# A change to a kernel

A Trainium2 kernel in raw Bass. Each change is traced through the code before it is run; then its result is given, and at the end why.

## The inputs

From the reference program:

~~~python
kernel_name = 'mk_xattn_ffn_d4_seqx_r8_6b7468'
~~~

The reference program's inputs, by name, type and shape:

~~~text
x: float32 [16, 256, 128]
ctx_1024: float32 [16, 64, 128]
mask_Bx1xSxS2_ik1: int32 [16, 1, 256, 64]
L0_xattn_Wq: float32 [128, 1024]
L0_xattn_Wk: float32 [128, 1024]
L0_xattn_Wv: float32 [128, 1024]
L0_xattn_Wo: float32 [1024, 128]
L0_xattn_bo: float32 [128]
L0_ffn_ln_g: float32 [128]
L0_ffn_ln_b: float32 [128]
L0_ffn_bn_g: float32 [128]
L0_ffn_bn_b: float32 [128]
L0_ffn_bn_mean: float32 [128]
L0_ffn_bn_var: float32 [128]
L0_ffn_Wr: float32 [128, 8]
L0_ffn_br: float32 [8]
L0_ffn_W_down: float32 [8, 128, 64]
L0_ffn_b_down: float32 [8, 64]
L0_ffn_W_up: float32 [8, 64, 128]
L0_ffn_b_up: float32 [8, 128]
L1_xattn_w_proj: float32 [128, 128]
L1_xattn_b_proj: float32 [128]
L1_ffn_gate_w: float32 [8, 128]
L1_ffn_gate_b: float32 [8]
L1_ffn_w1: float32 [8, 128, 176]
L1_ffn_b1: float32 [8, 176]
L1_ffn_w3: float32 [8, 128, 176]
L1_ffn_b3: float32 [8, 176]
L1_ffn_w2: float32 [8, 176, 128]
L1_ffn_b2: float32 [8, 128]
L1_ffn_sw1: float32 [128, 176]
L1_ffn_sb1: float32 [176]
L1_ffn_sw3: float32 [128, 176]
L1_ffn_sb3: float32 [176]
L1_ffn_sw2: float32 [176, 128]
L1_ffn_sb2: float32 [128]
L2_xattn_wq: float32 [128, 128]
L2_xattn_wk: float32 [128, 128]
L2_xattn_wv: float32 [128, 128]
L2_xattn_wo: float32 [128, 128]
L2_xattn_bo: float32 [128]
L2_ffn_sim_matrix: float32 [128, 16]
L2_ffn_gates: float32 [16]
L2_ffn_q_proj: float32 [16, 128, 128]
L2_ffn_k_proj: float32 [16, 128, 128]
L2_ffn_v_proj: float32 [16, 128, 128]
L2_ffn_o_proj: float32 [16, 128, 128]
L3_xattn_Wq: float32 [128, 128]
L3_xattn_bq: float32 [128]
L3_xattn_Wk: float32 [128, 128]
L3_xattn_bk: float32 [128]
L3_xattn_Wv: float32 [128, 128]
L3_xattn_bv: float32 [128]
L3_xattn_Wo: float32 [128, 128]
L3_xattn_bo: float32 [128]
L3_ffn_w_gate: float32 [384, 128]
L3_ffn_w_up: float32 [384, 128]
L3_ffn_w_down: float32 [128, 384]
~~~

## The kernel

This version passes the check below. Parts that the changes do not touch are left out, as marked.

~~~python
from contextlib import ExitStack
import concourse.bass as bass
from concourse import mybir
F32 = mybir.dt.float32
BF16 = mybir.dt.bfloat16
F32R = mybir.dt.float32r
I32 = mybir.dt.int32
ALU = mybir.AluOpType
ACT = mybir.ActivationFunctionType
AX = mybir.AxisListType
N_SUBLAYERS = 8
P = 128
B, S, SC = 16, 256, 64
TILES = B * S // P
# ... lines 15 to 35 left out
        self.sem, self.base = sem, Signal.PRIME
    def at(self, n):
        return n + self.base
class Steps:
    def __init__(self, eng, sig, i, per_iteration):
        self.eng, self.sig, self.i, self.n, self.k = eng, sig, i, per_iteration, 0
    def done(self, instruction):
        self.k += 1
        instruction.then_inc(self.sig.sem, 1)
        self.eng.wait_ge(self.sig.sem, self.sig.at(self.i * self.n + self.k))
    def end(self):
        assert self.k == self.n, (self.k, self.n)
class Program:
# ... lines 49 to 54 left out
    def end_block(self, counts):
        for name, n in counts.items():
            self.named[name].base += n
SIGNALS = [
    "ln_var", "ln_rstd", "ln_out", "ln_T", "xT_ready", "bias_added", "x_added",
    "ctx_ready", "kv_proj", "kv_ready", "khat_ready", "q_proj", "q_ready", "mask_ready",
    "scores", "shifted", "shifted_T", "probs", "heads_out", "heads_norm", "heads_T", "headsT_ready", "attn_proj",
    "dve_steps", "pool_steps", "act_steps", "ahead", "split", "up_scaled", "up_ready", "ctx_high", "ctx_split", "n_split", "q_split", "k_split", "khat_first", "x_split", "x_high", "x_loaded", "weights_qk", "inputs", "out_stored",
    "z_ready", "gate_logits", "gate_exp", "gate_ready", "gate_T", "gate_parts",
    "hidden", "hidden_b", "hidden_ready", "ffn_out", "ffn_outT", "ffn_outT_ready", "gate_bcast", "hidden_mul", "hidden_act",
# ... lines 65 to 71 stand in the diff
    for dst, src in pairs:
        eng.dma_start(dst, src).then_inc(signal.sem, 16)
def buffers(nc, ctx, tag):
    def sb(name, shape, dt=F32):
        return ctx.enter_context(nc.sbuf_tensor(f"{name}_{tag}", shape, dt))
    return sb
class Ahead:
    def __init__(self, tensors, loads, copies=(), splits=()):
        self.tensors, self.loads, self.copies, self.splits = tensors, loads, tuple(copies), tuple(splits)
# ... lines 81 to 83 left out
    def start(self, pr, sp):
        load(sp, pr.sig("ahead"), self.loads)
    def convert(self, pr, act):
        act.wait_ge(pr.sig("ahead").sem, pr.sig("ahead").at(16 * len(self.loads)))
        for dst, src in self.copies:
            pr.nc.scalar.activation(dst, src, ACT.Copy)
    def split(self, pr, pool):
        if self.splits:
            pool.wait_ge(pr.sig("ahead").sem, pr.sig("ahead").at(16 * len(self.loads)))
        for k, (raw, hi, lo) in enumerate(self.splits):
            pr.nc.gpsimd.tensor_copy(hi, raw).then_inc(pr.sig("split").sem, 1)
            pool.wait_ge(pr.sig("split").sem, pr.sig("split").at(k + 1))
            pr.nc.gpsimd.tensor_tensor(lo, raw, hi, ALU.subtract)
    @property
    def counts(self):
        return dict(ahead=16 * len(self.loads), split=len(self.splits))
def ln_buffers(sb):
    return dict(stats=sb("stats", [P, TPI, 6]), mv=sb("mv", [P, 4, TPI]), mean=sb("mean", [P, TPI]),
                vareps=sb("vareps", [P, TPI]), rstd=sb("rstd", [P, TPI]))
LN_STEPS = 3
def layernorm_vector(pr, dve, steps, i, w, x4, xn):
# ... lines 105 to 111 left out
    steps.done(nc.vector.tensor_tensor(mv[:, 1, :], st[:, :, 1], st[:, :, 4], ALU.subtract))
    nc.vector.tensor_scalar(w["mean"][:], mv[:, 0, :], 0.5, None, ALU.mult)
    steps.done(nc.vector.scalar_tensor_tensor(mv[:, 3, :], mv[:, 1, :], 0.25, mv[:, 1, :], ALU.mult, ALU.mult))
    nc.vector.scalar_tensor_tensor(w["vareps"][:], mv[:, 2, :], 1.0 / P, mv[:, 3, :], ALU.mult, ALU.add)\
        .then_inc(pr.sig("ln_var").sem, 1)
def layernorm_apply(pr, dve, w, x4, xn):
    for c in range(TPI):
        ins = pr.nc.vector.tensor_scalar(xn[:, c, :], x4[:, c, :], w["mean"][:, c:c + 1], w["rstd"][:, c:c + 1],
                                         ALU.subtract, ALU.mult)
    return ins
def layernorm_pool(pr, pool, n, w):
    pool.wait_ge(pr.sig("ln_var").sem, pr.sig("ln_var").at(n))
    pr.nc.gpsimd.tensor_tensor(w["rstd"][:], w["vareps"][:], w["mhalf"][:, 0:TPI], ALU.pow).then_inc(pr.sig("ln_rstd").sem, 1)
# ... lines 125 to 128 left out
def all_ln_buffers(sb):
    return dict(stats=sb("stats", [P, TILES, 6]), mv=sb("mv", [P, 4, TILES]), mean=sb("mean", [P, TILES]),
                vareps=sb("vareps", [P, TILES]), rstd=sb("rstd", [P, TILES]), mhalf=sb("mhalf32", [P, TILES]))
def all_ln_vector(pr, dve, done, w, x_sb, k=1):
# ... lines 133 to 139 left out
    done(nc.vector.tensor_tensor(mv[:, 1, :], st[:, :, 1], st[:, :, 4], ALU.subtract))
    nc.vector.tensor_scalar(w["mean"][:], mv[:, 0, :], 0.5, None, ALU.mult)
    done(nc.vector.scalar_tensor_tensor(mv[:, 3, :], mv[:, 1, :], 0.25, mv[:, 1, :], ALU.mult, ALU.mult))
    nc.vector.scalar_tensor_tensor(w["vareps"][:], mv[:, 2, :], 1.0 / P, mv[:, 3, :], ALU.mult, ALU.add)\
        .then_inc(pr.sig("ln_var").sem, 1)
# ... lines 145 to 151 left out
def all_rstd(pr, pool, w, k):
    pool.wait_ge(pr.sig("ln_var").sem, pr.sig("ln_var").at(k))
    for part in range(RSTD_PARTS):
        c = slice(part * RSTD_TILES, (part + 1) * RSTD_TILES)
        pr.nc.gpsimd.tensor_tensor(w["rstd"][:, c], w["vareps"][:, c], w["mhalf"][:, c], ALU.pow)\
            .then_inc(pr.sig("ln_rstd").sem, 1)
def wait_rstd(pr, dve, n, k=1):
    if n % RSTD_TILES == 0:
        dve.wait_ge(pr.sig("ln_rstd").sem, pr.sig("ln_rstd").at((k - 1) * RSTD_PARTS + n // RSTD_TILES + 1))
N_INPUTS = 16 * 5
def wide_attention(pr, x_sb, common, wt, ahead, st6):
    nc, s = pr.nc, pr.sig
    T4 = TPI * P
    with ExitStack() as ctx:
        def sb(name, shape, dt=F32):
            return ctx.enter_context(nc.sbuf_tensor(f"{name}_a0", shape, dt))
# ... lines 168 to 183 left out
        psF = ctx.enter_context(nc.psum_tensor("psF_a0", [P, T4], F32))
        block = ctx.enter_context(nc.Block())
        BODY = 2 * TPI
        def run_bodies(eng, step):
            for g in range(BODY):
                step(g // TPI, g, g)
            with eng.Fori(1, ITERS // 2 - 1) as i:
# ... lines 191 to 197 left out
        def unit_bank(index):
            if isinstance(index, int) and index < len(FIRST_UNITS):
                return (psT[:, 0:T4], index - 1) if index % 2 else (psF[:], index - 1)
            return psF[:], index
# ... lines 202 to 216 left out
        def _(sp):
            ahead.start(pr, sp)
        @block.gpsimd
        def _(pool):
            all_ln_pool(pr, pool, w)
            def copies(j, q):
# ... lines 223 to 227 left out
                nc.gpsimd.tensor_tensor(flat_l, flat, flat_h, ALU.subtract).then_inc(s("ctx_split").sem, 1)
            def bias(j):
                pool.wait_ge(s("ln_out").sem, s("ln_out").at(j + 1))
# ... lines 231 to 236 left out
            bias(0)
            bias(1)
            with pool.Fori(1, ITERS // 2) as i:
                for q in range(2):
# ... lines 241 to 243 left out
                    bias(j)
        @block.scalar
        def _(act):
            for k, m in enumerate((mk, nh)):
                for par in range(2):
                    act.wait_ge(s("q_proj").sem, s("q_proj").at(2 * k + par + 1))
                    nc.scalar.activation(m[:, par::2, :], psS[par][:].rearrange("p (h d) -> p h d", h=PAIRS), ACT.Copy)\
                        .then_inc(s("q_ready").sem, 1)
# ... lines 252 to 269 left out
            def exp(n, g):
                act.wait_ge(s("shifted").sem, s("shifted").at(n + 1))
                nc.scalar.activation(e[:, g % 4, :], e[:, g % 4, :], ACT.Exp, scale=float(SC) ** -0.5).then_inc(s("probs").sem, 1)
# ... lines 273 to 276 left out
            def step(j, n, g):
                todo = [(units_before(j, g % TPI) + k, u) for k, u in enumerate(units(j, g))]
# ... lines 279 to 285 left out
            for index, u in enumerate(FIRST_UNITS):
# ... lines 287 to 291 left out
            ahead.convert(pr, act)
        @block.tensor
        def _(pe):
            for k, (left, right) in enumerate(((wkT, wqT), (wvT, wo))):
                ready = s(("weights_qk", "inputs")[k])
                pe.wait_ge(ready.sem, ready.at((32, N_INPUTS)[k]))
                for par in range(2):
                    if k:
                        pe.wait_ge(s("q_ready").sem, s("q_ready").at(par + 1))
# ... lines 301 to 304 left out
            def unit(index, kind, j, q, u):
                bank, before = unit_bank(index)
                pe.wait_ge(s("front_ready").sem, s("front_ready").at(before))
                if kind == "x":
                    pe.wait_ge(s("ln_out").sem, s("ln_out").at(j + 1))
# ... lines 310 to 315 left out
                else:
                    v = u % 4
                    pe.wait_ge(s("ctx_split").sem, s("ctx_split").at(j + 1))
                    for m, (c_part, n_part) in enumerate(((cbl, nh), (cbh, nl), (cbh, nh))):
# ... lines 320 to 341 left out
            def step(j, n, g):
                todo = [(units_before(j, g % TPI) + k, u) for k, u in enumerate(units(j, g))]
# ... lines 344 to 356 left out
            pe.wait_ge(s("q_ready").sem, s("q_ready").at(4))
            for index, u in enumerate(FIRST_UNITS):
# ... lines 359 to 370 left out
        def _(dve):
# ... lines 372 to 375 left out
            def normalised_x(j, before):
                dve.wait_ge(s("front_out").sem, s("front_out").at(before))
                for c in range(TPI):
                    n = j * TPI + c
                    ins = nc.vector.tensor_scalar(xn[:, c, :], x_sb[:, bass.ds(n, 1), :].rearrange("p a d -> p (a d)"),
                                                  w["mean"][:, bass.ds(n, 1)], w["rstd"][:, bass.ds(n, 1)], ALU.subtract, ALU.mult)
                ins.then_inc(s("ln_out").sem, 1)
# ... lines 383 to 386 left out
            def shift(n, g):
                dve.wait_ge(s("maxed").sem, s("maxed").at(n + 1))
                dve.wait_ge(s("probs_T").sem, s("probs_T").at(n - 3))
                nc.vector.tensor_tensor(by_head(e[:, g % 4, :]), by_head(psS[g % 2][:]),
                                        smax[:, g % 2, :].unsqueeze(2).broadcast_to([P, H, SC]), ALU.subtract)\
                    .then_inc(s("shifted").sem, 1)
            def sums(n, g):
                dve.wait_ge(s("probs").sem, s("probs").at(n + 1))
# ... lines 395 to 428 left out
            dve.wait_ge(s("ln_rstd").sem, s("ln_rstd").at(1))
            normalised_x(0, 0)
            for par in range(2):
                dve.wait_ge(s("q_ready").sem, s("q_ready").at(3 + par))
                nc.vector.tensor_tensor(nl[:, par::2, :], psS[par][:].rearrange("p (h d) -> p h d", h=PAIRS), nh[:, par::2, :],
                                        ALU.subtract).then_inc(s("n_split").sem, 1)
# ... lines 435 to 440 left out
            dve.wait_ge(s("ln_rstd").sem, s("ln_rstd").at(RSTD_PARTS))
            run_bodies(dve, step)
            add(TILES - 1)
    n4, n1 = ITERS * TPI, ITERS
    pr.end_block(dict(**ahead.counts, x_loaded=16, weights_qk=32, inputs=N_INPUTS, ln_var=1, ln_rstd=RSTD_PARTS, stats_ready=1, pool_steps=1, dve_steps=2, ctx_ready=n1, ctx_high=n1, ctx_split=n1, n_split=2, ln_out=n1,
                      bias_added=n1, front_out=PER_ITER * n1, front_ready=PER_ITER * n1, q_proj=4, q_ready=4, scores=n4, maxed=n4,
                      shifted=n4, probs=n4, summed=n4, sums_inverted=n4, normed=n4, probs_T=n4, pT_ready=n4, attn_proj=n4,
                      x_added=n4))
def narrow_attention_weights(nc, ctx, dram, layer):
    sb = buffers(nc, ctx, f"a{layer}w")
    ws, cols, bo = sb("ws", [P, 4, P]), sb("cols", [P, 3]), sb("bo", [P, P])
    return Ahead({f"ws{layer}": ws, f"cols{layer}": cols, f"bo{layer}": bo},
                 [(ws[:], dram[f"L{layer}_w4"]), (cols[:], dram[f"L{layer}_cols"]),
                  (bo[:], dram[f"L{layer}_bo"].partition_broadcast(P))])
GROUPS = 4
GF = P // GROUPS
GK = 4 * SC
ST = BPI * P
MAXROW = 3 * GF
def narrow_attention(pr, x_sb, common, dram, layer, wt, ahead):
# ... lines 461 to 464 left out
    with ExitStack() as ctx:
        def sb(name, shape, dt=F32):
            return ctx.enter_context(nc.sbuf_tensor(f"{name}_a{layer}", shape, dt))
        w = dict(common)
        ident, ctxT, sel, ones = common["ident"], common["ctxT"], common["sel"], common["ones32"]
        ws, cols, bo = (wt[f"{k}{layer}"] for k in ("ws", "cols", "bo"))
# ... lines 471 to 477 left out
        qh, ql = sb("qh", [P, T4], F32R), sb("ql", [P, T4], F32R)
# ... lines 479 to 481 left out
        probs = sb("probs", [P, 2, GROUPS, 2, ST])
        heads = sb("heads", [P, 2, ST])
        w.update(ln_buffers(sb))
        psX = [ctx.enter_context(nc.psum_tensor(f"psX{c}_a{layer}", [P, T4], F32)) for c in range(2)]
        psY = [ctx.enter_context(nc.psum_tensor(f"psY{c}_a{layer}", [P, T4], F32)) for c in range(2)]
        psV = ctx.enter_context(nc.psum_tensor(f"psV_a{layer}", [P, T4], F32))
        psT = ctx.enter_context(nc.psum_tensor(f"psT_a{layer}", [P, T4], F32))
# ... lines 489 to 494 stand in the diff
            def load_mask(j):
                sp.wait_ge(s("mask_ready").sem, s("mask_ready").at(j))
                sp.dma_start(maskf[:, 0, :], dram["mask"][:, j, :]).then_inc(s("wraw").sem, 16)
                sp.dma_start(maskf[:, 1, :], dram["maskT"][:, j, :]).then_inc(s("wraw").sem, 16)
            def stack(j):
                if j >= 2:
# ... lines 501 to 515 stand in the diff
        @block.gpsimd
        def _(pool):
            nc.gpsimd.memset(mP[:], 0.0).then_inc(s("mP_zeroed").sem, 1)
            nc.gpsimd.memset(vs[:], 0.0).then_inc(s("v_zeroed").sem, 1)
            def add_bias(j):
                pool.wait_ge(s("ln_out").sem, s("ln_out").at(j + 1))
                if layer == 3 and not j:
# ... lines 523 to 529 left out
            ahead.split(pr, pool)
        @block.scalar
        def _(act):
            def keys_high(k):
                act.wait_ge(s("k_proj").sem, s("k_proj").at(k + 1))
                nc.scalar.activation(kh[:, k * T4:(k + 1) * T4], psY[k][:], ACT.Identity, bias=cols[:, 1:2])\
                    .then_inc(s("k_high").sem, 1)
            def front_x(j):
                act.wait_ge(s("ln_T").sem, s("ln_T").at(j + 1))
# ... lines 539 to 548 stand in the diff
                    act.wait_ge(s("heads_out").sem, s("heads_out").at(2 * (j - 1)))
                for b in range(BPI):
                    v = psF[:, b * P:(b + 1) * P].rearrange("p (g e a d) -> p g e a d", e=2, a=2, d=dv)
                    for e in range(2):
                        for a in range(2):
                            r, col = slice(a * SC, (a + 1) * SC), e * 2 * dv + a * dv
                            ins = nc.scalar.activation(vs[r, j % 2, b, e::2, col:col + dv], v[r, :, e, a, :], ACT.Copy)
                ins.then_inc(s("v_ready").sem, 1)
            def front_k(j, heads_of):
                act.wait_ge(s("k_spread").sem, s("k_spread").at(j + 1))
# ... lines 559 to 561 left out
                for h in heads_of:
                    ins = nc.scalar.activation(ks[0:MAXROW, j % 2, :, :, h * SC:(h + 1) * SC], src, ACT.Copy,
                                               scale=common["rowmask"][0:MAXROW, h:h + 1])
                    ins.then_inc(s("k_ready").sem, 1)
            def max_rows(b):
                act.wait_ge(s("max_T").sem, s("max_T").at(b + 1))
                j, p = b // 2, b % 2
                nc.scalar.activation(xs[MAXROW:P, j % 2, :, p * ST:(p + 1) * ST],
                                     psT[MAXROW:P, ST:2 * ST].unsqueeze(1).broadcast_to([P - MAXROW, GROUPS, ST]), ACT.Copy)\
                    .then_inc(s("max_ready").sem, 1)
            def exp(b, g):
# ... lines 573 to 578 stand in the diff
                keys_high(k)
            if layer == 3:
                nc.scalar.activation(xT[:, 0:P], ident[:], ACT.Identity, bias=cols[:, 2:3], scale=0.0).then_inc(s("bv_ready").sem, 1)
                act.wait_ge(s("bv_proj").sem, s("bv_proj").at(1))
            def maxima_off(q, b):
                nc.scalar.activation(ks[MAXROW:P, q, b, :, :], probs[MAXROW:P, 0, :, 0, :], ACT.Copy)\
                    .then_inc(s("kmax_ready").sem, 1)
# ... lines 586 to 589 left out
            act.wait_ge(s("kmax").sem, s("kmax").at(16))
            maxima_off(0, 0)
            front_q(1)
            act.wait_ge(s("v_zeroed").sem, s("v_zeroed").at(1))
# ... lines 594 to 615 left out
            ahead.convert(pr, act)
        @block.tensor
        def _(pe):
            ctx3 = ctxT[:].rearrange("p (b k) -> p b k", b=B)
            def keys(k):
                nc.tensor.matmul(psY[k][:], wk, ctx3[:, 8 * k:8 * k + 8, 0:SC], start=True, stop=True).then_inc(s("k_proj").sem, 1)
            def front_x(j):
                pe.wait_ge(s("ln_out").sem, s("ln_out").at(j + 1))
                for c in range(TPI):
                    ins = nc.tensor.transpose(psF[:, c * P:(c + 1) * P], xn[:, c, :], ident[:])
                ins.then_inc(s("ln_T").sem, 1)
            def front_q(j):
                pe.wait_ge(s("xT_ready").sem, s("xT_ready").at(j + 1))
                nc.tensor.matmul(psF[:], wq, xT[:], start=True, stop=True).then_inc(s("q_proj").sem, 1)
            def front_v(j):
                for b in range(BPI):
                    ins = nc.tensor.matmul(psF[:, b * P:(b + 1) * P], ctx3[:, 2 * j + b, :], wv, start=True, stop=True)
                ins.then_inc(s("v_proj").sem, 1)
            def front_k(j):
                for g in range(GROUPS):
                    for m, part in enumerate((kh, kl)):
                        ins = nc.tensor.matmul(psP[:, g * P:(g + 1) * P], sel[:, 4 * m + g, :], part[:, j * P:(j + 1) * P],
                                               start=m == 0, stop=m == 1)
                ins.then_inc(s("k_spread").sem, 1)
            def scores(b, h):
# ... lines 641 to 644 left out
                    nc.tensor.matmul(psY[h % 2][:], common["identb"][:],
                                     maskb[:, j % 2, 0, (2 * p + c) * SC:(2 * p + c + 1) * SC].unsqueeze(1).broadcast_to([P, 8, SC]),
                                     start=True, stop=False)
                for e in range(2):
                    g = 2 * (h % 2) + e
                    t = p * ST + c * P
                    ins = nc.tensor.matmul(psY[h % 2][:, e * GK:(e + 1) * GK], xs[0:MAXROW, j % 2, g, t:t + P],
# ... lines 652 to 658 stand in the diff
            def max_T(b):
                pe.wait_ge(s("maxed").sem, s("maxed").at(4 * b + 4))
                pe.wait_ge(s("x_added").sem, s("x_added").at(max(0, b - 2)))
                if b:
                    pe.wait_ge(s("max_ready").sem, s("max_ready").at(b))
                for c in range(2):
                    ins = nc.tensor.transpose(psT[:, ST + c * P:ST + (c + 1) * P], mP[:, b % 2, c, :], ident[:])
                ins.then_inc(s("max_T").sem, 1)
            def scores_T(b, g):
                j, p = b // 2, b % 2
                pe.wait_ge(s("max_ready").sem, s("max_ready").at(b + 1))
                pe.wait_ge(s("probs").sem, s("probs").at(max(0, 4 * b + g - 1)))
# ... lines 671 to 677 left out
            def heads_out(b, part):
                j, p = b // 2, b % 2
                pe.wait_ge(s("probs").sem, s("probs").at(4 * b + 4))
# ... lines 681 to 683 left out
                for e in range(2):
                    for g in range(GROUPS):
                        left = ones[:, e, :] if part else vs[:, j % 2, p, 2 * g + e, :]
                        ins = nc.tensor.matmul(psV[GF * g:GF * g + GF, part * ST:(part + 1) * ST], left,
                                               probs[:, b % 2, g, e, :], start=e == 0, stop=e == 1)
                if part:
                    ins.then_inc(s("heads_out").sem, 1)
            def project(b):
                pe.wait_ge(s("heads_norm").sem, s("heads_norm").at(b + 1))
                pe.wait_ge(s("max_ready").sem, s("max_ready").at(min(B, b + 3)))
# ... lines 694 to 703 left out
            pe.wait_ge(s("k_split").sem, s("k_split").at(2))
# ... lines 705 to 710 left out
            pe.wait_ge(s("k_ready").sem, s("k_ready").at(4))
# ... lines 712 to 720 left out
            max_T(0)
            pe.wait_ge(s("kmax_ready").sem, s("kmax_ready").at(4))
            for b in range(B):
# ... lines 724 to 747 left out
                if more:
                    max_T(b + 1)
# ... lines 750 to 757 left out
                if p and j + 2 < ITERS:
                    pe.wait_ge(s("k_ready").sem, s("k_ready").at(4 * j + 8))
                    front_k(j + 2)
            project(B - 2)
            for part in range(2):
                heads_out(B - 1, part)
# ... lines 764 to 766 left out
        def _(dve):
# ... lines 768 to 777 left out
            def front_xn(j):
                dve.wait_ge(s("ln_rstd").sem, s("ln_rstd").at(j + 1))
                dve.wait_ge(s("ln_T").sem, s("ln_T").at(j))
                layernorm_apply(pr, dve, w, tile4(x_sb, j), xn).then_inc(s("ln_out").sem, 1)
            def keys_low(k):
                dve.wait_ge(s("k_high").sem, s("k_high").at(k + 1))
                c = slice(k * T4, (k + 1) * T4)
                nc.vector.scalar_tensor_tensor(kl[:, c], psY[k][:], cols[:, 1:2], kh[:, c], ALU.add, ALU.subtract)\
# ... lines 786 to 795 stand in the diff
                if b >= 2:
                    dve.wait_ge(s("max_T").sem, s("max_T").at(b - 1))
                col = MAXROW + 8 * (h % 2)
                nc.vector.tensor_reduce(mP[:, b % 2, h // 2, col:col + 8], psY[h % 2][:].rearrange("p (h k) -> p h k", h=8),
                                        axis=AX.X, op=ALU.max).then_inc(s("maxed").sem, 1)
            def normalise(b):
                dve.wait_ge(s("heads_out").sem, s("heads_out").at(b + 1))
# ... lines 803 to 825 left out
            dve.wait_ge(s("mP_zeroed").sem, s("mP_zeroed").at(1))
# ... lines 827 to 844 left out
                if not p and j + 3 < ITERS:
                    front_ln(j + 3)
                if p and j + 3 < ITERS:
                    front_xn(j + 3)
                if masked and not p and j + 1 < ITERS:
                    front_mask(j + 1)
            add(B - 2)
# ... lines 852 to 858 stand in the diff
    if masked:
        counts.update(mask_ready=n1, wraw=32 * n1)
    if layer == 3:
        counts.update(bv_ready=2, bv_proj=1)
    pr.end_block(counts)
def first_max(nc, steps, src, onehot, top, scratch, desc):
    shape = list(src.shape)
# ... lines 866 to 871 left out
def three_parts(nc, steps, src, parts, hi, rest, mid, n):
    steps.done(nc.vector.tensor_copy(hi, src))
    nc.vector.tensor_copy(parts[:, :, 0:n], hi)
    steps.done(nc.vector.tensor_tensor(rest, src, hi, ALU.subtract))
    steps.done(nc.vector.tensor_copy(mid, rest))
    nc.vector.tensor_copy(parts[:, :, n:2 * n], mid)
    return nc.vector.tensor_tensor(parts[:, :, 2 * n:3 * n], rest, mid, ALU.subtract)
def layer0_ffn_weights(nc, ctx, dram):
    sb = buffers(nc, ctx, "f0w")
    E = L0_E
    t = dict(wd=sb("wd", [P, E * WD]), wu=sb("wu", [WD, E * P]), wr=sb("wr", [P, E]), br=sb("br", [P, E]),
             cols=sb("cols", [P, 6]), desc=sb("desc", [P, E]), st=sb("st", [P, TILES, 6]))
    return Ahead(t, [(t["wd"][:], dram["F0_wd"]), (t["wu"][:], dram["F0_wu"]), (t["wr"][:], dram["F0_wr"]),
                     (t["cols"][:], dram["F0_cols"]),
                     (t["br"][:], dram["F0_br"].partition_broadcast(P)), (t["desc"][:], dram["desc8"].partition_broadcast(P))])
def layer0_ffn(pr, x_sb, common, wt):
    nc, s = pr.nc, pr.sig
    E, HID = L0_E, L0_H
    T4 = TPI * P
    with ExitStack() as ctx:
        def sb(name, shape, dt=F32):
            return ctx.enter_context(nc.sbuf_tensor(f"{name}_f0", shape, dt))
        ident = common["ident"]
        wd, wu, wr, br, cols, desc, st6 = (wt[k] for k in ("wd", "wu", "wr", "br", "cols", "desc", "st"))
# ... lines 896 to 901 left out
        which = sb("which", [P, B], I32)
# ... lines 903 to 911 left out
        def _(pool):
# ... lines 913 to 916 left out
            pool.wait_ge(s("ln_var").sem, s("ln_var").at(1))
            for part in range(RSTD_PARTS):
                c = slice(part * RSTD_TILES, (part + 1) * RSTD_TILES)
                nc.gpsimd.tensor_tensor(rstd[:, c], arg[:, c], mhalf[:, c], ALU.pow).then_inc(s("ln_rstd").sem, 1)
            nc.gpsimd.memset(ones[:], 1.0).then_inc(s("pool_steps").sem, 1)
        @block.scalar
        def _(act):
            nc.scalar.activation(bn[:, 0:1], cols[:, 0:1], ACT.Copy, bias=EPS).then_inc(s("act_steps").sem, 1)
            for b in range(B):
                act.wait_ge(s("ln_T").sem, s("ln_T").at(b // BPI + 1))
                nc.scalar.activation(zT[:, b * S:(b + 1) * S], psT[b // BPI % 2][:, b % BPI * S:(b % BPI + 1) * S], ACT.Identity,
                                     scale=cols[:, 4:5], bias=cols[:, 5:6], accum_out=zs[:, b:b + 1]).then_inc(s("z_ready").sem, 1)
            act.wait_ge(s("gate_logits").sem, s("gate_logits").at(2))
            nc.scalar.activation(ex[:], lg[:], ACT.Exp).then_inc(s("gate_exp").sem, 1)
            for b in range(B):
                act.wait_ge(s("ffn_out").sem, s("ffn_out").at(b - DEEP + 1))
                act.wait_ge(s("hidden").sem, s("hidden").at(b + 1))
                nc.scalar.activation(hT[0:HID, b % DEEP, :], psH[b % DEEP][0:HID, 0:S], ACT.Relu, bias=wsel[0:HID, b, HID:WD])\
                    .then_inc(s("hidden_ready").sem, 1)
        @block.tensor
        def _(pe):
            for i in range(ITERS):
                pe.wait_ge(s("ln_out").sem, s("ln_out").at(i + 1))
# ... lines 940 to 968 left out
        def _(dve):
# ... lines 970 to 975 left out
            st.done(nc.vector.tensor_tensor(mv[:, 1, :], st6[:, :, 1], st6[:, :, 4], ALU.subtract))
            nc.vector.tensor_scalar(mean[:], mv[:, 0, :], 0.5, None, ALU.mult)
            st.done(nc.vector.scalar_tensor_tensor(mv[:, 3, :], mv[:, 1, :], 0.25 * (1.0 + EPS), mv[:, 1, :], ALU.mult, ALU.mult))
            nc.vector.scalar_tensor_tensor(arg[:], mv[:, 2, :], (1.0 + EPS) / P, mv[:, 3, :], ALU.mult, ALU.add)\
                .then_inc(s("ln_var").sem, 1)
            for n in range(TILES):
                wait_rstd(pr, dve, n)
                ins = nc.vector.tensor_scalar(xn[:, n, :], x_sb[:, n, :], mean[:, n:n + 1], rstd[:, n:n + 1],
                                              ALU.subtract, ALU.mult)
                if n % TPI == TPI - 1:
                    ins.then_inc(s("ln_out").sem, 1)
            nc.vector.memset(hT[HID:WD, :, :], 1.0).then_inc(s("ones_row").sem, 1)
            dve.wait_ge(s("pool_steps").sem, s("pool_steps").at(2))
            st.done(nc.vector.tensor_tensor(bn[:, 1:2], bn[:, 1:2], cols[:, 1:2], ALU.mult))
            nc.vector.tensor_scalar(bn[:, 2:3], bn[:, 1:2], 1.0 / S, None, ALU.mult)
            st.done(nc.vector.tensor_tensor(bn[:, 3:4], bn[:, 1:2], cols[:, 3:4], ALU.mult))
            st.done(nc.vector.tensor_tensor(bn[:, 3:4], cols[:, 2:3], bn[:, 3:4], ALU.subtract))
# ... lines 993 to 1001 left out
            nc.vector.tensor_tensor(lg[:], lg[:], top[:].unsqueeze(2).broadcast_to(full), ALU.subtract)\
# ... lines 1003 to 1023 left out
    pr.end_block(dict(act_steps=1, pool_steps=3, ones_row=1, dve_steps=NST, ln_var=1, ln_rstd=RSTD_PARTS, maxed=1,
                      ln_out=ITERS, ln_T=ITERS, z_ready=B, scaled=1, gate_logits=2, gate_exp=1, gate_ready=2 * B,
                      hidden=B, hidden_ready=B, ffn_out=B, x_added=B))
def layer1_ffn_weights(nc, ctx, dram):
    sb = buffers(nc, ctx, "f1w")
    E, NE, CH = L1_E, L1_E + 1, L1_CH
    t = dict(w1=sb("w1", [P, L1_ALL]), w3=sb("w3", [P, L1_ALL]), w2=sb("w2", [P, CH, P]), cols=sb("cols", [P, 2 * CH]),
# ... lines 1031 to 1034 left out
    return Ahead(t, [(t["gw"][:], dram["F1_gw"]), (t["gb"][:], dram["F1_gb"].partition_broadcast(P)),
                     (t["desc"][:], dram["desc8"].partition_broadcast(P)), (t["cols"][:], dram["F1_cols"]),
# ... lines 1037 to 1039 left out
def layer1_ffn(pr, x_sb, common, wt):
    nc, s = pr.nc, pr.sig
    E, NE, CH = L1_E, L1_E + 1, L1_CH
    T4 = TPI * P
    with ExitStack() as ctx:
        def sb(name, shape, dt=F32):
            return ctx.enter_context(nc.sbuf_tensor(f"{name}_f1", shape, dt))
        w = dict(common)
        ident = common["ident"]
        w1h, w1l, w3h, w3l, w2, cols, gw, gb, desc, b2, selb = (wt[k] for k in ("w1h", "w1l", "w3h", "w3l", "w2", "cols", "gw", "gb", "desc", "b2", "selb"))
# ... lines 1050 to 1068 left out
        def run_bodies(eng, body):
            body(0, True, False)
            with eng.Fori(1, ITERS // 2 - 1) as i:
# ... lines 1072 to 1080 left out
        def _(act):
# ... lines 1082 to 1092 left out
            def bias(n, g):
                r = slice(0, rows[g % CH])
                act.wait_ge(s("hidden").sem, s("hidden").at(n + 1))
                nc.scalar.activation(t3[r, g % 2, :], psU[g % 2][r, 1, :], ACT.Identity, bias=cols[r, CH + g % CH:CH + g % CH + 1])\
# ... lines 1097 to 1105 left out
            def body(i, first, last):
                for p in range(2):
                    j = 2 * i + p
                    for k in range(CH):
                        g = p * CH + k
                        bias(i * BODY + g, g)
# ... lines 1112 to 1129 left out
        def _(pe):
            pe.wait_ge(s("pool_steps").sem, s("pool_steps").at(2))
            def front_x(j):
                pe.wait_ge(s("ln_out").sem, s("ln_out").at(j + 1))
# ... lines 1134 to 1146 left out
            def up(n, g):
# ... lines 1148 to 1150 left out
                for half, hi, lo in ((1, w3h, w3l), (0, w1h, w1l)):
                    for m, (wt_part, x_part) in enumerate(((lo, xh), (hi, xl), (hi, xh))):
                        ins = nc.tensor.matmul(psU[g % 2][r, half, :], wt_part[:, cs], x_part[:, q, :], start=m == 0, stop=m == 2)
# ... lines 1154 to 1212 left out
        def _(dve):
# ... lines 1214 to 1223 left out
            def front_xn(j):
                dve.wait_ge(s("ln_rstd").sem, s("ln_rstd").at(j + 1))
                layernorm_apply(pr, dve, w, tile4(x_sb, j), xn).then_inc(s("ln_out").sem, 1)
            def front_split(j, q):
                dve.wait_ge(s("xT_ready").sem, s("xT_ready").at(j + 1))
                nc.vector.tensor_tensor(xl[:, q, :], xT[:, q, :], xh[:, q, :], ALU.subtract).then_inc(s("x_split").sem, 1)
            def front_shift(j, steps):
# ... lines 1231 to 1233 left out
                nc.vector.tensor_tensor(lg[:], lps, top[:].unsqueeze(2).broadcast_to(g4), ALU.subtract)\
# ... lines 1235 to 1251 left out
            def multiply(n, g):
# ... lines 1253 to 1255 left out
                nc.vector.scalar_tensor_tensor(g_[r, g % 2, :], psU[g % 2][r, 0, :], cols[r, k:k + 1], t3[r, g % 2, :],
# ... lines 1257 to 1307 left out
    n1, n4 = ITERS, ITERS * TPI
    pr.end_block(dict(pool_steps=2, x_split=n1, dve_steps=NST * n1, ln_var=n1, ln_rstd=n1, ln_out=n1, ln_T=n1, xT_ready=n1,
                      gate_logits=2 * n1, gate_exp=n1, gate_ready=n1, gate_T=n1, gate_parts=n1, hidden=n1 * CH, hidden_b=n1 * CH,
                      hidden_mul=n1 * CH, hidden_act=n1 * CH, hidden_ready=n1 * CH, gate_bcast=n1 * CH, ffn_out=n1, ffn_outT=n1,
                      ffn_outT_ready=n1, x_added=n4))
def layer2_ffn_weights(nc, ctx, dram):
    sb = buffers(nc, ctx, "f2w")
    E = L2_E
    t = {k: sb(k, [P, E, P]) for k in ("wq", "wk", "wv", "wo")}
    t.update(sim=sb("sim", [P, E]), ones=sb("ones", [P, P]), sg=sb("sg", [P, E]), desc=sb("desc", [P, E]),
             tri32=sb("tri32", [P, P]), tri=sb("tri", [P, P], BF16), self32=sb("self32", [P, E * P]),
             selb=sb("selb", [P, E * P], BF16))
# ... lines 1320 to 1327 left out
def layer2_ffn(pr, x_sb, common, wt):
    nc, s = pr.nc, pr.sig
    E = L2_E
    T4 = TPI * P
    with ExitStack() as ctx:
        def sb(name, shape, dt=F32):
            return ctx.enter_context(nc.sbuf_tensor(f"{name}_f2", shape, dt))
        w = dict(common)
# ... lines 1336 to 1371 left out
        def run_mains(eng, main):
            main(0, 0)
            main(1, 1)
            with eng.Fori(1, ITERS // 2 - 1) as i:
# ... lines 1376 to 1409 left out
        def _(act):
            nc.scalar.activation(simsq[:], sim[:], ACT.Square).then_inc(s("act_steps").sem, 1)
            nc.scalar.activation(sg[:], sg[:], ACT.Exp, scale=-1.0).then_inc(s("act_steps").sem, 1)
            def front_squares(j):
                act.wait_ge(s("ln_out").sem, s("ln_out").at(j + 1))
# ... lines 1415 to 1432 left out
            def main(j, q):
# ... lines 1434 to 1447 left out
                for c in range(TPI):
                    nk = P * (c % 2 + 1)
                    act.wait_ge(s("maxed").sem, s("maxed").at(j * TPI + c + 1))
                    nc.scalar.activation(p[:, c, 0:nk], psA[c][:, 0:nk], ACT.Exp, bias=nmax[:, c:c + 1],
                                         accum_out=rs[:, c:c + 1]).then_inc(s("probs").sem, 1)
# ... lines 1453 to 1472 left out
        def _(pe):
# ... lines 1474 to 1477 left out
            def front_x(j):
                pe.wait_ge(s("ln_out").sem, s("ln_out").at(j + 1))
# ... lines 1480 to 1539 left out
            def main(j, q):
# ... lines 1541 to 1543 left out
                for e in range(E):
# ... lines 1545 to 1549 left out
                    if e == 0:
                        pe.wait_ge(s("scaled").sem, s("scaled").at(qn(j, 1)))
                        for n, w32 in enumerate((wq, wk, wv)):
                            ins = nc.tensor.matmul(psQKV[n][:], w32[:, e, :], xs[:, r, :], start=True, stop=False)
                    else:
                        pe.wait_ge(s("x_split").sem, s("x_split").at(split_no(j, e) + 1))
                        for n, (hi_w, lo_w) in enumerate(whl):
                            for m, (wp, xp) in enumerate(((lo_w, xsh), (hi_w, xsl), (hi_w, xsh))):
# ... lines 1558 to 1595 left out
        def _(dve):
# ... lines 1597 to 1614 left out
            def front_xn(j):
                dve.wait_ge(s("ln_rstd").sem, s("ln_rstd").at(j + 1))
                dve.wait_ge(s("ln_T").sem, s("ln_T").at(j))
                layernorm_apply(pr, dve, w, tile4(x_sb, j), xn).then_inc(s("ln_out").sem, 1)
# ... lines 1619 to 1621 left out
            def front_gate(j, steps):
# ... lines 1623 to 1626 left out
                steps.done(nc.vector.tensor_tensor(lg[:], lg[:], sg[:].unsqueeze(1).broadcast_to(g4), ALU.subtract))
# ... lines 1628 to 1636 left out
            def front_mask(steps):
                nc.vector.tensor_tensor(lg[:], gated[:], top[:].unsqueeze(2).broadcast_to(g4), ALU.subtract)\
# ... lines 1639 to 1656 left out
            def low_part(j, e):
                dve.wait_ge(s("x_high").sem, s("x_high").at(split_no(j, e) + 1))
                nc.vector.tensor_tensor(xsl[:, e % RING, :], xs[:, e % RING, :], xsh[:, e % RING, :], ALU.subtract)\
# ... lines 1660 to 1666 left out
            def normalise(j, c):
                nk = P * (c % 2 + 1)
                dve.wait_ge(s("probs").sem, s("probs").at(j * TPI + c + 1))
# ... lines 1670 to 1732 left out
    n1, n4 = ITERS, ITERS * TPI
    pr.end_block(dict(x_high=(E - 1) * n1, x_split=(E - 1) * n1, pool_steps=2 + n1, act_steps=2, dve_steps=2 + NST * n1, ln_var=n1, ln_rstd=n1, ln_out=n1,
                      ln_T=n1, xT_ready=n1, gate_logits=n1 + 1, gate_ready=n1 + 2, gate_exp=2 * n1, gate_T=n1, gate_parts=n1,
                      absmax=n1, quant=n1, gate_bcast=2 * E * n1, scaled=2 * E * n1, hidden=2 * E * n1,
# ... lines 1737 to 1749 left out
    return Ahead(dict(wraw=wraw), [(wraw[:], dram["F3_w"])])
def layer3_ffn(pr, x_sb, common, wt):
# ... lines 1752 to 1756 left out
    with ExitStack() as ctx:
        def sb(name, shape, dt=F32):
            return ctx.enter_context(nc.sbuf_tensor(f"{name}_f3", shape, dt))
# ... lines 1760 to 1777 left out
        def part(t, r):
# ... lines 1779 to 1793 left out
        with nc.Block() as block:
# ... lines 1795 to 1808 left out
            def _(pe):
# ... lines 1810 to 1814 left out
                for i in range(ITERS):
                    pe.wait_ge(s("ln_out").sem, s("ln_out").at(i + 1))
# ... lines 1817 to 1821 left out
            def _(dve):
# ... lines 1823 to 1834 left out
                def largest(i):
                    dve.wait_ge(s("ln_out").sem, s("ln_out").at(i + 1))
                    nc.vector.tensor_reduce(am[:, X, i:i + 1], xq[:, i % 2, 0, :], axis=AX.X, op=ALU.max,
                                            apply_absolute_value=True).then_inc(s("maxed").sem, 1)
                for i in range(ITERS):
# ... lines 1840 to 1846 left out
                    ins.then_inc(s("ln_out").sem, 1)
# ... lines 1848 to 1853 left out
        pr.end_block(dict(ln_var=1, ln_rstd=RSTD_PARTS, absmax=1, gmax=1, vT=3, v_ready=3, ln_T=ITERS, xT_ready=ITERS,
                          quant=1, ln_out=ITERS, maxed=ITERS, dve_steps=NW, stats_ready=1, pool_steps=1))
# ... lines 1856 to 1904 left out
        pr.end_block(dict(absmax=2, gmax=2, quant=ITERS, scaled=ITERS, hidden=ITERS * NP, hidden_b=ITERS * NP, maxed=ITERS * 2,
                          dve_steps=2 * SC_STEPS))
# ... lines 1907 to 1958 left out
        pr.end_block(dict(absmax=1, gmax=1, quant=ROWS, scaled=ROWS, up_scaled=ROWS, up_ready=ROWS, hidden_act=ROWS, hidden=ROWS,
                          hidden_ready=ROWS, hidden_mul=ROWS, maxed=ROWS, dve_steps=SC_STEPS + 1))
# ... lines 1961 to 1985 left out
        pr.end_block(dict(absmax=1, gmax=1, scaled=ROWS, quant=ROWS, maxed=ROWS, dve_steps=SC_STEPS + 1))
        with nc.Block() as block:
# ... lines 1988 to 2001 left out
            def _(act):
                def quantise(i, k):
                    act.wait_ge(s("ffn_out").sem, s("ffn_out").at(i - 1))
                    nc.scalar.activation(xq[:, k, :, :], gt[:, :, bass.ds(i, 1), :].rearrange("p n a t -> p (n a) t"),
                                         ACT.Identity, bias=magic[:], scale=inv[:, O:O + 1]).then_inc(s("scaled").sem, 1)
# ... lines 2007 to 2027 left out
        pr.end_block(dict(scaled=ITERS, quant=ITERS, ffn_out=ITERS, x_added=ITERS))
# ... lines 2029 to 2086 left out
def laid_out(inp):
# ... lines 2088 to 2100 left out
    kmax = np.zeros((GF, GROUPS, 4, SC), np.float32)
# ... lines 2102 to 2177 left out
~~~

## The check

Each version is built for the chip and then run in the instruction-level simulator with its race detector on. The run must end, and the outputs must be finite and agree with the reference within bounds. A version can fail by a data race, a semaphore race, a deadlock, NaN or inf, wrong values, a read of memory that it has not written, or a refusal by the build. The simulator fills memory that was never written with NaN and refuses most reads of bytes that still belong to an earlier tile. The race detector takes semaphore waits and drains, with what follows from them, as order. Queue order serves between TensorE's matmuls and transposes, except in the row-tile case below; on another engine it does not order a compute instruction's write after an earlier compute instruction's read, whatever the distance. It also counts as data races, when nothing orders them, two engines on one PSUM bank and 32-partition quadrant, reads included; two matmuls from different row tiles of one tiling mode into one bank and quadrant; and two Pool instructions in which different Q7 cores both read or both write the same 16 partitions, the cores being counted from each operand's start partition. A wait on an engine's compute instruction covers its earlier compute instructions. Most reads of SBUF or PSUM bytes last written under another tensor's name are refused, padding included.

## Change 1, to the kernel above

~~~diff
--- before.py
+++ after.py
@@ -65,7 +65,7 @@
     "scaled", "qkv", "qkv_ready", "vT", "v_ready", "maxed", "pT", "pT_ready", "ao", "ao_ready",
     "absmax", "gmax", "quant", "wraw", "routes_kept", "sums_inverted",
     "front_out", "front_ready", "stats_ready", "probs_T", "normed", "summed",
-    "k_proj", "k_high", "kmax", "kmax_ready", "stacked0", "stacked1", "mP_zeroed", "v_zeroed", "v_proj", "k_spread", "k_ready", "max_T", "max_ready",
+    "k_proj", "k_high", "kmax", "kmax_ready", "stacked0", "stacked1", "stacked2", "stacked3", "mP_zeroed", "v_zeroed", "v_proj", "k_spread", "k_ready", "max_T", "max_ready",
     "ones_row", "scores_T", "bv_ready", "bv_proj",
 ]
 def load(eng, signal, pairs):
@@ -489,6 +489,14 @@
         psF = ctx.enter_context(nc.psum_tensor(f"psF_a{layer}", [P, T4], F32))
         psP = ctx.enter_context(nc.psum_tensor(f"psP_a{layer}", [P, T4], F32))
         block = ctx.enter_context(nc.Block())
+        def q_parts(j):
+            if j == 1:
+                return tuple(probs[:, 1, g, :, :].rearrange("p e t -> p (e t)").bitcast(F32R) for g in (2, 3))
+            return qh[:], ql[:]
+        def stacked(j, half):
+            return s(f"stacked{half + 2 * (j % 2)}")
+        def wait_stacked(eng, j, half):
+            eng.wait_ge(stacked(j, half).sem, stacked(j, half).at(96 * (j // 2 + 1)))
         @block.sync
         def _(sp):
             sp.dma_start(probs[MAXROW:P, 0, :, 0, :], dram["kmax"]).then_inc(s("kmax").sem, 16)
@@ -501,15 +509,16 @@
                     sp.wait_ge(s("scores_T").sem, s("scores_T").at(8 * (j - 1)))
                 sp.wait_ge(s("q_ready").sem, s("q_ready").at(j + 1))
                 sp.wait_ge(s("q_split").sem, s("q_split").at(j + 1))
+                high, low = q_parts(j)
                 for g in range(GROUPS):
-                    for r, part in enumerate((qh, qh, ql)):
+                    for r, part in enumerate((high, high, low)):
                         sp.dma_start(xs[GF * r:GF * r + GF, j % 2, g, :].bitcast(F32), part[GF * g:GF * g + GF, :].bitcast(F32))\
-                            .then_inc(s(f"stacked{g // 2}").sem, 16)
+                            .then_inc(stacked(j, g // 2).sem, 16)
             if masked:
                 load_mask(0)
             for j in range(ITERS):
                 stack(j)
-                if not j:
+                if j == 1:
                     ahead.start(pr, sp)
                 if masked and j + 1 < ITERS:
                     load_mask(j + 1)
@@ -539,10 +548,10 @@
                 nc.scalar.activation(xT[:], psF[:], ACT.Copy).then_inc(s("xT_ready").sem, 1)
             def front_q(j):
                 act.wait_ge(s("q_proj").sem, s("q_proj").at(j + 1))
-                if j:
+                if j >= 2:
                     for half in range(2):
-                        act.wait_ge(s(f"stacked{half}").sem, s(f"stacked{half}").at(96 * j))
-                nc.scalar.activation(qh[:], psF[:], ACT.Identity, bias=cols[:, 0:1]).then_inc(s("q_ready").sem, 1)
+                        wait_stacked(act, j - 1 if j > 2 else 0, half)
+                nc.scalar.activation(q_parts(j)[0], psF[:], ACT.Identity, bias=cols[:, 0:1]).then_inc(s("q_ready").sem, 1)
             def front_v(j):
                 act.wait_ge(s("v_proj").sem, s("v_proj").at(j + 1))
                 if j >= 2:
@@ -573,6 +582,9 @@
                 act.wait_ge(s("scores_T").sem, s("scores_T").at(4 * b + g + 1))
                 if b >= 2:
                     act.wait_ge(s("heads_out").sem, s("heads_out").at(b - 1))
+                if b == 1 and g >= 2:
+                    for half in range(2):
+                        wait_stacked(act, 1, half)
                 nc.scalar.activation(probs[:, b % 2, g, :, :], psX[g % 2][:].rearrange("p (e t) -> p e t", e=2), ACT.Exp,
                                      scale=float(dv) ** -0.5).then_inc(s("probs").sem, 1)
             for k in range(2):
@@ -652,7 +664,7 @@
                                            ks[0:MAXROW, j % 2, p, g, :], start=not masked, stop=not masked or e == 1)
                 ins.then_inc(s("scores").sem, 1)
             def stacks(j, half):
-                pe.wait_ge(s(f"stacked{half}").sem, s(f"stacked{half}").at(96 * (j + 1)))
+                wait_stacked(pe, j, half)
                 pe.wait_ge(s("k_ready").sem, s("k_ready").at(4 * j + 4))
                 if masked:
                     pe.wait_ge(s("mask_ready").sem, s("mask_ready").at(j + 1))
@@ -786,10 +798,11 @@
                     .then_inc(s("k_split").sem, 1)
             def front_q(j):
                 dve.wait_ge(s("q_ready").sem, s("q_ready").at(j + 1))
-                if j:
+                if j >= 2:
                     for half in range(2):
-                        dve.wait_ge(s(f"stacked{half}").sem, s(f"stacked{half}").at(96 * j))
-                nc.vector.scalar_tensor_tensor(ql[:], psF[:], cols[:, 0:1], qh[:], ALU.add, ALU.subtract)\
+                        wait_stacked(dve, j - 1 if j > 2 else 0, half)
+                high, low = q_parts(j)
+                nc.vector.scalar_tensor_tensor(low, psF[:], cols[:, 0:1], high, ALU.add, ALU.subtract)\
                     .then_inc(s("q_split").sem, 1)
             def largest(b, h):
                 dve.wait_ge(s("scores").sem, s("scores").at(4 * b + h + 1))
@@ -852,7 +865,7 @@
             normalise(B - 1)
             add(B - 1)
     n1 = ITERS
-    counts = dict(**ahead.counts, k_proj=2, k_high=2, k_split=2, kmax=16, kmax_ready=4, stacked0=96 * n1, stacked1=96 * n1, mP_zeroed=1, v_zeroed=1, ln_var=n1, ln_rstd=n1, ln_out=n1,
+    counts = dict(**ahead.counts, k_proj=2, k_high=2, k_split=2, kmax=16, kmax_ready=4, stacked0=48 * n1, stacked1=48 * n1, stacked2=48 * n1, stacked3=48 * n1, mP_zeroed=1, v_zeroed=1, ln_var=n1, ln_rstd=n1, ln_out=n1,
                   bias_added=n1, ln_T=n1, xT_ready=n1, q_proj=n1, q_ready=n1, q_split=n1, v_proj=n1, v_ready=n1, k_spread=n1,
                   k_ready=4 * n1, scores=4 * B, maxed=4 * B, max_T=B, max_ready=B, scores_T=4 * B, probs=4 * B, heads_out=B,
                   sums_inverted=B, heads_norm=B, attn_proj=B, x_added=B, dve_steps=n1 * LN_STEPS)
~~~

### Trace

1. The hunks in order.
 - Hunk 1 adds the names `stacked2` and `stacked3` to `SIGNALS`.
 - Hunk 2 adds `q_parts(j)`, which for j == 1 gives `probs[:, 1, 2]` and `probs[:, 1, 3]` as F32R, else `qh`, `ql`. It also adds `stacked(j, half)` (semaphore index half + 2*(j%2)) and `wait_stacked` (value 96*(j//2+1)).
 - Hunk 3 makes `stack(j)` read those parts and increment the parity semaphore, and moves `ahead.start` from after stack(0) to after stack(1).
 - Hunk 4, ACT `front_q`: j=1 has no stacked wait, j=2 waits for stack 0, j>2 for stack j-1. The output goes to `q_parts(j)[0]`.
 - Hunk 5, ACT `exp`: for b == 1, g >= 2 it waits for both halves of stack 1.
 - Hunk 6, PE `stacks` uses `wait_stacked`.
 - Hunk 7, DVE `front_q`: same rule as ACT, output `low`.
 - Hunk 8, end counts: four entries of 48*n1.

2. Names. The listed signals come to 98 with the two new ones, if each takes one semaphore. The Trainium skill overview gives 256 semaphores per NeuronCore, of which some are reserved; room is left for these. The creation code is left out, but the new names stand in the same list as the old.

3. Shapes. `probs` is [P, 2, 4, 2, ST] with ST = BPI*P = 256. `probs[:, 1, g, :, :]` is [P, 2, 256], contiguous, and flattens to 512 = T4 columns, the width of `qh`. It is 4-byte data bitcast to a 4-byte dtype. `part[GF * g:GF * g + GF, :]` now indexes an AP; `v[r, :, e, a, :]` already indexes a rearranged AP. The operands start at partition 0 in SBUF, so ACT output and DVE output/input are legal. Rounding happens on write to an F32R view, as before. The owner name is `probs` for writer and reader.

4. Counts. There are ITERS = 8 iterations. Per stack, half 0 takes g = 0, 1 with three DMAs each: 6*16 = 96; the same for half 1. Parity 0 has j = 0, 2, 4, 6: 384; parity 1 has 1, 3, 5, 7: 384. 48*8 = 384. Waits: j=0 at 96, j=1 at 96 (other semaphores), j=2 at 192, j=7 at 384. `end_block` advances each base by 384, so the next layer starts aligned.

5. Can increments of two stacks mix on one semaphore? The DMA page warns that two DMAs in flight on one semaphore can fill each other's count. Stacks 0 and 1 may now be in flight together, but they use different semaphores. Stack 2 shares with stack 0: it waits `scores_T` at 8*(2-1) = 8, which PE reaches only after `stacks(0, half)` saw 96. It also waits q_ready at 3, after ACT's wait on stack 0. Stack 3 shares with stack 1 and waits scores_T at 16, behind PE's wait for stack 1. For j=6, scores_T at 40 covers iteration 4. Within one stack the wait is for the full 96, all six DMAs. No mixing.

6. The waiters against the next increments of the same semaphore. ACT's waits in exp(1, 2) and exp(1, 3) are for 96 on semaphores 2 and 3, whose next increments come from stack 3 behind scores_T 16. `scores_T(b, g)` waits probs at 4b+g-1, so the last one of b=3 waits probs 14, after exp(1, 3) (probs 8). DVE's front_q(2) waits 96 on semaphores 0 and 1; stack 2 waits q_split at 3, which follows. For j=3 both engines wait 192 on 0 and 1, and stack 4 needs q_ready 5 and q_split 5. These close.

7. Reuse of `qh`/`ql`. At j=2 ACT writes `qh`, last read by the DMAs of stack 0 and by DVE front_q(0). The wait on both halves of stack 0 covers the DMAs, and those were issued after q_split 1, which covers the DVE read. DVE's write of `ql` is behind its own wait. At j=3 the last reader is stack 2, waited as j-1 = 2. At j=7 it is stack 6, at 384 on semaphores 0 and 1. Ordered.

8. The borrowed bytes in `probs`, slot 1, groups 2 and 3. Before: the kmax DMA fills and `maxima_off` reads `probs[MAXROW:P, 0, :, 0, :]`, slot 0 only. ACT front_q(1) is the first printed writer of group 2, and DVE front_q(1) writes group 3 after q_ready 2. Stack 1 reads both after q_ready 2 and q_split 2.
 After: exp(0, g) writes slot 0. exp(1, 0) and exp(1, 1) write groups 0 and 1, disjoint. exp(1, 2) and exp(1, 3) wait for both halves, hence all twelve DMAs, since every g reads high and low. Those DMAs follow q_split 2, so the DVE write of low and DVE read of high are ordered too. exp(3, 2) is later on ACT, behind heads_out 2. `heads_out(1, ...)` on PE reads slot 1 only after probs 8. No race, and no stale value.

9. Does the early exp wait close a cycle? ACT exp(1, 2) needs stack 1, which needs q_ready 2, q_split 2 and SP arriving there. ACT's `front_q(1)` is printed in the prologue, before the `v_zeroed` wait, so it precedes the exps. q_split 2 comes from DVE front_q(1), whose call line is left out; its own wait is now only q_ready 2. The V projection of iteration 0 uses `psF`, the bank DVE reads there, and is needed for heads_out(0), so DVE's split must come early; nothing printed makes it depend on exp(1, 2). SP: stack(0), then in a masked layer load_mask(1), which waits mask_ready at 1. PE `stacks(0, ...)` also waits mask_ready 1 before the first scores, so that is met before any exp. No cycle from printed lines.

10. What else did the removed j=1 wait order? It gave completion of stack 0 before ACT and DVE front_q(1). Users of stack 0's result: PE reads `xs[0:MAXROW, 0]` behind its own `wait_stacked`; ACT `max_rows` writes rows 96 to 127, disjoint from the DMA rows 0 to 95. Stack 1 writes `xs` slot 1 while stack 0 writes slot 0. On `psF`, DVE still waits q_ready before reading, so ACT and DVE do not meet there; after front_v(0), the next PE write by front_x(2) waits ln_out 3 from DVE. The left-out PE lines hold the order before front_v(0), but q_split 2 keeps its meaning of DVE having finished with `psF`.

11. `ahead.start` after stack(1). Its waiters are `ahead.convert` and `ahead.split`, at the ends of ACT and Pool. SP reaches stack(1)'s end without them, so the loads are merely later. The count does not change.

12. Weighing. The riskiest access is the write of exp(1, 2) and exp(1, 3) over the parked halves of q for j=1; it is closed by `wait_stacked(act, 1, half)` over both halves. The shared semaphores are closed by parity plus the scores_T wait. The remaining risk is the unseen place of DVE front_q(1). The forecast is a pass.

Verdict before the run: it passes the check (chance of passing: 88 in 100).

### Result

The version passed the check. It also gave the right result on a Trainium2 chip.

## Why change 1 passed

A near version failed with a semaphore race:

~~~text
SemaphoreRace: SP (I-3473) increments semaphore 183:stacked0 from 104 to 120 and is not ordered after PE (I-4081)'s wait for it >= 104, which can be met by SP (I-3459) (incremented it to 24), SP (I-3460) (incremented it to 40), SP (I-3461) (incremented it to 56), SP (I-3462) (incremented it to 72), SP (I-3463) (incremented it to 88), SP (I-3464) (incremented it to 104) and also by SP (I-3460) (incremented it to 40), SP (I-3461) (incremented it to 56), SP (I-3462) (incremented it to 72), SP (I-3463) (incremented it to 88), SP (I-3464) (incremented it to 104) and this update: on hardware the wait may pass after either.
~~~

From that version to this one:

~~~diff
--- before.py
+++ after.py
@@ -66,5 +66,5 @@
     "absmax", "gmax", "quant", "wraw", "routes_kept", "sums_inverted",
     "front_out", "front_ready", "stats_ready", "probs_T", "normed", "summed",
-    "k_proj", "k_high", "kmax", "kmax_ready", "stacked0", "stacked1", "mP_zeroed", "v_zeroed", "v_proj", "k_spread", "k_ready", "max_T", "max_ready",
+    "k_proj", "k_high", "kmax", "kmax_ready", "stacked0", "stacked1", "stacked2", "stacked3", "mP_zeroed", "v_zeroed", "v_proj", "k_spread", "k_ready", "max_T", "max_ready",
     "ones_row", "scores_T", "bv_ready", "bv_proj",
 ]
@@ -494,4 +494,8 @@
                 return tuple(probs[:, 1, g, :, :].rearrange("p e t -> p (e t)").bitcast(F32R) for g in (2, 3))
             return qh[:], ql[:]
+        def stacked(j, half):
+            return s(f"stacked{half + 2 * (j % 2)}")
+        def wait_stacked(eng, j, half):
+            eng.wait_ge(stacked(j, half).sem, stacked(j, half).at(96 * (j // 2 + 1)))
         @block.sync
         def _(sp):
@@ -510,5 +514,5 @@
                     for r, part in enumerate((high, high, low)):
                         sp.dma_start(xs[GF * r:GF * r + GF, j % 2, g, :].bitcast(F32), part[GF * g:GF * g + GF, :].bitcast(F32))\
-                            .then_inc(s(f"stacked{g // 2}").sem, 16)
+                            .then_inc(stacked(j, g // 2).sem, 16)
             if masked:
                 load_mask(0)
@@ -547,5 +551,5 @@
                 if j >= 2:
                     for half in range(2):
-                        act.wait_ge(s(f"stacked{half}").sem, s(f"stacked{half}").at(96 * j))
+                        wait_stacked(act, j - 1 if j > 2 else 0, half)
                 nc.scalar.activation(q_parts(j)[0], psF[:], ACT.Identity, bias=cols[:, 0:1]).then_inc(s("q_ready").sem, 1)
             def front_v(j):
@@ -581,5 +585,5 @@
                 if b == 1 and g >= 2:
                     for half in range(2):
-                        act.wait_ge(s(f"stacked{half}").sem, s(f"stacked{half}").at(192))
+                        wait_stacked(act, 1, half)
                 nc.scalar.activation(probs[:, b % 2, g, :, :], psX[g % 2][:].rearrange("p (e t) -> p e t", e=2), ACT.Exp,
                                      scale=float(dv) ** -0.5).then_inc(s("probs").sem, 1)
@@ -661,5 +665,5 @@
                 ins.then_inc(s("scores").sem, 1)
             def stacks(j, half):
-                pe.wait_ge(s(f"stacked{half}").sem, s(f"stacked{half}").at(96 * (j + 1)))
+                wait_stacked(pe, j, half)
                 pe.wait_ge(s("k_ready").sem, s("k_ready").at(4 * j + 4))
                 if masked:
@@ -797,5 +801,5 @@
                 if j >= 2:
                     for half in range(2):
-                        dve.wait_ge(s(f"stacked{half}").sem, s(f"stacked{half}").at(96 * j))
+                        wait_stacked(dve, j - 1 if j > 2 else 0, half)
                 high, low = q_parts(j)
                 nc.vector.scalar_tensor_tensor(low, psF[:], cols[:, 0:1], high, ALU.add, ALU.subtract)\
@@ -862,5 +866,5 @@
             add(B - 1)
     n1 = ITERS
-    counts = dict(**ahead.counts, k_proj=2, k_high=2, k_split=2, kmax=16, kmax_ready=4, stacked0=96 * n1, stacked1=96 * n1, mP_zeroed=1, v_zeroed=1, ln_var=n1, ln_rstd=n1, ln_out=n1,
+    counts = dict(**ahead.counts, k_proj=2, k_high=2, k_split=2, kmax=16, kmax_ready=4, stacked0=48 * n1, stacked1=48 * n1, stacked2=48 * n1, stacked3=48 * n1, mP_zeroed=1, v_zeroed=1, ln_var=n1, ln_rstd=n1, ln_out=n1,
                   bias_added=n1, ln_T=n1, xT_ready=n1, q_proj=n1, q_ready=n1, q_split=n1, v_proj=n1, v_ready=n1, k_spread=n1,
                   k_ready=4 * n1, scores=4 * B, maxed=4 * B, max_T=B, max_ready=B, scores_T=4 * B, probs=4 * B, heads_out=B,
~~~

The easiest place to break was PE's wait for stack 0. `q_parts(1)` gives q of iteration 1 its own bytes in `probs`, so ACT and DVE no longer wait for stack 0, and SP can issue stack 1 while stack 0 is in flight.

The near version still used `s(f"stacked{g // 2}")` for both stacks. Its message shows base 8: PE's wait for >= 104 is 8 + 96. Six increments, I-3459 to I-3464, meet it, but so do I-3460 to I-3464 plus I-3473. I-3473 is likely stack 1's first DMA on that half. PE could then read `xs` before one stack-0 DMA had landed. The DMA page of the Trainium skill warns of this for DMAs in flight on one semaphore.

In the original kernel the `if j:` wait at `96 * j` in ACT's `front_q`, ahead of `q_ready`, held stack 1 back until stack 0 had landed.

Here `return s(f"stacked{half + 2 * (j % 2)}")` puts stacks 0 and 1 on different semaphores. Stacks j and j + 2 share one, but stack j + 2 waits for `scores_T` at 8 * (j + 1), which PE reaches only after its own wait for stack j. Eight stacks give 4 * 96 = 384 = 48 * 8 per semaphore, so `end_block` agrees.

The trace in hindsight. The forecast was right. Step 5 decided it: different semaphores for stacks 0 and 1, and `scores_T` at 8 and 16 holding back stacks 2 and 3. The near version's message is the mixing that step asked about. Steps 4, 6 and 7 recount correctly: 384 per semaphore, `probs` 14 for the last `scores_T` of b=3, 384 for stack 6.



Steps 9 and 10 rested partly on left-out lines: the place of DVE's `front_q(1)` call, and PE's order of uses of `psF`, where step 10's "next PE write by front_x(2)" was a guess. The pass settles for the simulator that there is no deadlock and no race on `psF` or on the borrowed `probs` groups; the chip run adds a right result.

To carry over. When a buffer is doubled so that the next batch of DMAs can start before the last has landed, check whether both batches count on one semaphore; a wait for the first batch's total can be filled by the second unless each batch in flight has its own semaphore.
